# A change to a kernel

A Trainium2 kernel in Tile for eight cores. Each change is traced through the code before it is run; then its result is given, and at the end why.

## The inputs

From the reference program:

~~~python
kernel_name = 'mk_seq_postln_d2_jaxref_r8_3eb1c5'
~~~

The reference program's inputs, by name, type and shape, before any split over the cores:

~~~text
L0_attn_x: bfloat16 [16, 256, 128]
L0_attn_norm_scale: bfloat16 [128]
L0_attn_wq: bfloat16 [128, 16, 64]
L0_attn_wk: bfloat16 [128, 16, 64]
L0_attn_wv: bfloat16 [128, 16, 64]
L0_attn_w_out: bfloat16 [16, 64, 128]
L0_attn_b_out: bfloat16 [128]
L0_ffn_router_w: bfloat16 [128, 8]
L0_ffn_router_b: bfloat16 [8]
L0_ffn_sw1: bfloat16 [128, 256]
L0_ffn_sb1: bfloat16 [256]
L0_ffn_sw2: bfloat16 [256, 128]
L0_ffn_sb2: bfloat16 [128]
L0_ffn_rw1: bfloat16 [8, 128, 256]
L0_ffn_rb1: bfloat16 [8, 256]
L0_ffn_rw2: bfloat16 [8, 256, 128]
L0_ffn_rb2: bfloat16 [8, 128]
L1_attn_Wqkv: bfloat16 [384, 128]
L1_attn_Wproj: bfloat16 [128, 128]
L1_attn_bproj: bfloat16 [128]
L1_ffn_router_w: bfloat16 [8, 128]
L1_ffn_w1: bfloat16 [8, 512, 128]
L1_ffn_w2: bfloat16 [8, 128, 512]
~~~

## The kernel

This version passes the check below.

~~~python
import random
import concourse.bass as bass
import concourse.tile as tile
from concourse import mybir
from concourse.masks import make_identity
F32 = mybir.dt.float32
BF = mybir.dt.bfloat16
ALU = mybir.AluOpType
ACT = mybir.ActivationFunctionType
AX = mybir.AxisListType
LAT = {
    ("P", "P"): 0, ("V", "V"): 127, ("A", "A"): 180, ("G", "G"): 110,
    ("P", "V"): 197, ("P", "A"): 197, ("P", "G"): 197,
    ("V", "P"): 160, ("V", "A"): 130, ("V", "G"): 155,
    ("A", "P"): 160, ("A", "V"): 141, ("A", "G"): 155,
    ("G", "P"): 130, ("G", "V"): 80, ("G", "A"): 100,
}
SWITCH = 1300
TRIALS = 100
class Plan:
    def __init__(self, banks, ready=None, tag=""):
        self.tag, self.group = tag, 0
        self.spread, self.jitter = 6000, 300
        self.cls, self.limits = {}, {}
        self.ops, self.writer, self.readers = [], {}, {}
        self.banks = {c: [None] * n for c, n in banks.items()}
        self.kind, self.users = {}, {}
        self.ready = ready or {}
        self.view = {}
    def op(self, alts, r=(), w=(), ps=(), new=None, table=None, acc=None):
        if isinstance(alts, tuple):
            alts = [alts]
        i = len(self.ops)
        deps, t0 = set(), 0
        for k in list(r) + list(ps):
            if k in self.writer:
                deps.update(self.writer[k])
            t0 = max(t0, self.ready.get(k, 0))
            self.readers.setdefault(k, []).append(i)
        for k in w:
            deps.update(self.readers.get(k, ()))
            deps.update(self.writer.get(k, ()))
            self.writer[k], self.readers[k] = [i], []
        if acc:
            deps.add(self.writer[acc][0])
            self.writer[acc].append(i)
            ps = list(ps) + [acc]
        if new:
            self.kind[new[0]] = new[1]
            self.users[new[0]] = []
            self.writer[new[0]] = [i]
            ps = list(ps) + [new[0]]
        for k in set(ps):
            self.users[k].append(i)
        deps.discard(i)
        self.ops.append((alts, sorted(deps), new, set(ps), table, t0, self.group))
        return i
    def simulate(self, seed):
        ops, n, prio = self.ops, len(self.ops), self.prio[:]
        if seed:
            rnd = random.Random(seed)
            group = {}
            for i in range(n):
                g = ops[i][6]
                if g not in group:
                    group[g] = rnd.uniform(-1, 1) * self.spread
                prio[i] += group[g] + rnd.uniform(-1, 1) * self.jitter
        need = [len(o[1]) for o in ops]
        live = [i for i in range(n) if not need[i]]
        fin, eng, free_at = [0] * n, [None] * n, {}
        now = {"P": 0, "V": 0, "A": 0, "G": 0}
        left = {k: len(u) for k, u in self.users.items()}
        pool = {c: [(0, j) for j in range(len(b))] for c, b in self.banks.items()}
        inuse = {c: 0 for c in self.limits}
        table, held, order = None, {}, []
        clock = Clock()
        data = [None] * n
        for _ in range(n):
            best = None
            for i in live:
                alts, deps, new, ps, tb, t0, _g = ops[i]
                if data[i] is None:
                    data[i] = [max([t0] + [fin[d] + LAT[eng[d], e] for d in deps]) for (e, c, _) in alts]
                bank_t = 0
                if new:
                    c = new[1]
                    cl = self.cls.get(c, c)
                    if not pool[cl] or (c in inuse and inuse[c] >= self.limits[c]):
                        continue
                    if c in inuse and any(sum(inuse[x] for x in pairs if x != c) + (inuse[c] if c in pairs else 0) + 1 > 7 for pairs in (("H", "Y"), ("Y", "M")) if c in pairs):
                        continue
                    bank_t = min(pool[cl])[0]
                for a, (e, c, _) in enumerate(alts):
                    st = max(data[i][a], bank_t, now[e])
                    pen = SWITCH if e == "A" and tb and table and tb != table else 0
                    key = (st + pen, -prio[i], c)
                    if best is None or key < best[0]:
                        best = (key, i, a, st, pen)
            if best is None:
                return 1e9, None
            _, i, a, st, pen = best
            alts, deps, new, ps, tb, t0, _g = ops[i]
            e, c, fn = alts[a]
            live.remove(i)
            if e == "P":
                c = clock.run(st, c)
            eng[i], fin[i] = e, st + c + pen
            now[e] = fin[i]
            if e == "A" and tb:
                table = tb
            bank = None
            if new:
                cl = self.cls.get(new[1], new[1])
                f = min(pool[cl])
                pool[cl].remove(f)
                bank = held[new[0]] = (cl, f[1])
                if new[1] in inuse:
                    inuse[new[1]] += 1
            for k in ps:
                left[k] -= 1
                free_at[k] = max(free_at.get(k, 0), fin[i])
                if not left[k]:
                    pool[held[k][0]].append((free_at[k] + 200, held[k][1]))
                    if self.kind[k] in inuse:
                        inuse[self.kind[k]] -= 1
            for j in succ_done(self.succ[i], need):
                live.append(j)
            order.append((i, a, bank))
        return max(fin), order
    def solve(self, trials):
        ops, n = self.ops, len(self.ops)
        self.succ = [[] for _ in range(n)]
        for i, o in enumerate(ops):
            for d in o[1]:
                self.succ[d].append(i)
        self.prio = [0] * n
        for i in reversed(range(n)):
            e, c, _ = ops[i][0][0]
            self.prio[i] = c + max((self.prio[j] + LAT[e, ops[j][0][0][0]] for j in self.succ[i]), default=0)
        best = min((self.simulate(seed) for seed in range(trials)), key=lambda r: r[0])
        print("PLANLEN", best[0], "crit", max(self.prio))
        return best[1]
    def emit(self, trials=1):
        for i, a, bank in self.solve(trials):
            alts, _, new, _, _, _, _ = self.ops[i]
            if new:
                self.view[new[0]] = self.banks[bank[0]][bank[1]]
            alts[a][2]()
def succ_done(succ, need):
    for j in succ:
        need[j] -= 1
        if not need[j]:
            yield j
class Clock:
    WINDOW, ENTRY = 3413.0, 3060.0
    def __init__(self):
        self.cols, self.streak = {}, {-1: 0}
    def state(self, k):
        if k not in self.streak:
            prev = self.state(k - 1)
            self.streak[k] = prev + 1 if self.cols.get(k - 1, 0) >= self.ENTRY else 0
        return self.streak[k]
    def run(self, t, ns, count=True):
        k = int(t // self.WINDOW)
        s = self.state(k)
        d = ns * (1.95 / 1.2 if s == 0 else 1.95 / 2.4 if s == 1 else 1)
        if count:
            self.cols[k] = self.cols.get(k, 0) + ns * 1.95
        return d
def mm(n):
    return max(27.0, n * 0.513)
def pe(n, c):
    return n * mm(c)
def dve(n, two=False, ptr=0):
    return n * (0.52 if two else 1.04) + 65 + 60 * ptr
def act(n, ptr=0, sb=False):
    return n * 0.833 + (93 if sb else 50) + 93 * ptr
def input_shard_spec():
    return {"L0_attn_x": (("core_a", "core_b", "hbm"), None, None)}
def kernel(tc, ins, outs):
    nc = tc.nc
    out = outs[0]
    ins = {k: v[tuple(slice(None) for _ in v.shape)] for k, v in ins.items()}
    V, S, G, T, SY = nc.vector, nc.scalar, nc.gpsimd, nc.tensor, nc.sync
    with (
        tc.sbuf_pool(name="wts", bufs=1) as wp,
        tc.sbuf_pool(name="act", bufs=1) as ap,
    ):
        x_sb = ap.tile([128, 2, 2, 128], BF, name="x_sb")
        SY.dma_start(out=x_sb[:], in_=ins["L0_attn_x"].rearrange("b (p t) d -> p b t d", t=2))
        wq = wp.tile([128, 1024], BF, name="wq")
        wk = wp.tile([128, 1024], BF, name="wk")
        wv = wp.tile([128, 1024], BF, name="wv")
        S.dma_start(out=wq[:], in_=ins["L0_attn_wq"].rearrange("d h e -> d (h e)"))
        nsc = wp.tile([128, 1], BF, name="nsc")
        SY.dma_start(out=nsc[:], in_=ins["L0_attn_norm_scale"].unsqueeze(1))
        SY.dma_start(out=wk[:], in_=ins["L0_attn_wk"].rearrange("d h e -> d (h e)"))
        SY.dma_start(out=wv[:], in_=ins["L0_attn_wv"].rearrange("d h e -> d (h e)"))
        wo = wp.tile([128, 8, 128], BF, name="wo")
        SY.dma_start(out=wo[:], in_=ins["L0_attn_w_out"].rearrange("h e d -> (h e) d").rearrange("(t p) d -> p t d", p=128))
        hf4 = wp.tile([128, 4], F32, name="hf4")
        G.memset(hf4[:], -0.5)
        ident = wp.tile([128, 128], BF, name="ident")
        make_identity(nc, ident[:])
        rt0 = wp.tile([128, 8], BF, name="rt0")
        SY.dma_start(out=rt0[:], in_=ins["L0_ffn_router_w"])
        w1a = wp.tile([128, 9, 256], BF, name="w1a")
        SY.dma_start(out=w1a[:, 0, :], in_=ins["L0_ffn_sw1"])
        SY.dma_start(out=w1a[:, 1:9, :], in_=ins["L0_ffn_rw1"].rearrange("e d h -> d e h"))
        w2a = wp.tile([128, 9, 2, 128], BF, name="w2a")
        SY.dma_start(out=w2a[:, 0, :, :], in_=ins["L0_ffn_sw2"].rearrange("(t p) d -> p t d", p=128))
        SY.dma_start(out=w2a[:, 1:9, :, :], in_=ins["L0_ffn_rw2"].rearrange("e (t p) d -> p e t d", p=128))
        b1b = wp.tile([128, 18], BF, name="b1b")
        SY.dma_start(out=b1b[:, 0:2], in_=ins["L0_ffn_sb1"].rearrange("(t p) -> p t", p=128), allow_slow_non_contiguous=True)
        SY.dma_start(out=b1b[:, 2:18], in_=ins["L0_ffn_rb1"].rearrange("e (t p) -> p (e t)", p=128), allow_slow_non_contiguous=True)
        one0 = wp.tile([128, 128], BF, name="one0")
        bias = wp.tile([128, 128 + 128 + 8], BF, name="bias")
        rb2 = wp.tile([128, 128], BF, name="rb2")
        V.memset(one0[:], 0.0)
        V.memset(one0[0:1, :], 1.0)
        V.memset(bias[:], 0.0)
        V.memset(rb2[:], 0.0)
        SY.dma_start(out=bias[0:1, 0:128], in_=ins["L0_attn_b_out"].unsqueeze(0))
        SY.dma_start(out=bias[0:1, 128:256], in_=ins["L1_attn_bproj"].unsqueeze(0))
        SY.dma_start(out=bias[0:1, 256:264], in_=ins["L0_ffn_router_b"].unsqueeze(0))
        SY.dma_start(out=rb2[0:8, :], in_=ins["L0_ffn_rb2"])
        SY.dma_start(out=rb2[8:9, :], in_=ins["L0_ffn_sb2"].unsqueeze(0))
        wqkvT = wp.tile([128, 384], BF, name="wqkvT")
        SY.dma_start_transpose(out=wqkvT[:], in_=ins["L1_attn_Wqkv"])
        wpT = wp.tile([128, 128], BF, name="wpT")
        SY.dma_start_transpose(out=wpT[:], in_=ins["L1_attn_Wproj"])
        rt1n = wp.tile([8, 128], BF, name="rt1n")
        SY.dma_start(out=rt1n[:], in_=ins["L1_ffn_router_w"])
        w1b = wp.tile([128, 8, 512], BF, name="w1b")
        SY.dma_start_transpose(out=w1b[:].rearrange("p e h -> p (e h)"), in_=ins["L1_ffn_w1"].rearrange("e h d -> (e h) d"))
        w2b = wp.tile([128, 4, 8, 128], BF, name="w2b")
        w2flat = ins["L1_ffn_w2"].rearrange("e d h -> (e d) h")
        for ht in range(4):
            SY.dma_start_transpose(out=w2b[:, ht, :, :].rearrange("p e d -> p (e d)"), in_=w2flat[:, ht * 128:(ht + 1) * 128])
        hT = ap.tile([128, 2, 256], BF, name="hT")
        hb = ap.tile([128, 4, 128], BF, name="hb")
        nscf = wp.tile([128, 1], F32, name="nscf")
        b1f = wp.tile([128, 18], F32, name="b1f")
        rt1 = wp.tile([128, 8], BF, name="rt1")
        wqkvP = wp.tile([128, 384], BF, name="wqkvP")
        qT = ap.tile([128, 8, 2, 256], BF, name="qT")
        kT = ap.tile([128, 8, 2, 256], BF, name="kT")
        v0 = ap.tile([128, 2, 2, 16, 65], BF, name="v0")
        NP = 6
        pbuf = [ap.tile([128, 2, 2, 256], BF, name=f"p{i}") for i in range(NP)]
        o_sbs = [ap.tile([128, 2, 16, 64], BF, name=f"o_sb{b}") for b in range(2)]
        oTs = [ap.tile([128, 8, 256], BF, name=f"oT{b}") for b in range(2)]
        rza = ap.tile([128, 2, 8, 2, 2], F32, name="rza")
        xs = {}
        for n in (1, 2, 3):
            for b in range(2):
                xs[n, b] = (
                    ap.tile([128, 2, 128], BF, name=f"x{n}h{b}"),
                    ap.tile([128, 2, 128], BF, name=f"x{n}l{b}"),
                    ap.tile([128, 256], BF, name=f"x{n}hT{b}"),
                    ap.tile([128, 256], BF, name=f"x{n}lT{b}"),
                )
        x4 = [ap.tile([128, 2, 128], BF, name=f"x4{b}") for b in range(2)]
        wt0 = ap.tile([128, 2, 2, 128], BF, name="wt0")
        qkvs = {(b, t): ap.tile([128, 400], BF, name=f"qkv{b}{t}") for b in range(2) for t in range(2)}
        def small(shape, name, dt=F32):
            return ap.tile([128] + shape, dt, name=name)
        yss = {(b, t): small([128], f"ys{b}{t}") for b in range(2) for t in range(2)}
        x32s = {(b, t): small([128], f"x32{b}{t}") for b in range(2) for t in range(2)}
        zs = [small([2, 8, 128], f"z{b}", BF) for b in range(2)]
        prs = [small([16, 16, 8], f"pr{t}", BF) for t in range(2)]
        pr2s = [small([16, 9, 16], f"pr2{t}", BF) for t in range(2)]
        g3s = [[small([2, 256], f"g3{b}{i}", BF) for i in range(8)] for b in range(2)]
        bfv = lambda ps: ps.bitcast(BF)
        A = Plan(
            {"H": 2, "M": 4},
            ready={"x": 2300, "nsc": 3200, "wq": 3400, "wk": 4200, "wv": 5000, "wo": 6000},
        )
        def layernorm(P, yn, n, b, t, final=False):
            nm = f"{n}{b}{t}" + P.tag
            st, mv, ve, rstd = small([6], "st" + nm), small([2], "mv" + nm), small([1], "ve" + nm), small([1], "rstd" + nm)
            y = lambda: P.view[yn][:, 0:128]
            P.op(("V", 198, lambda: V.bn_stats(out=st[:], in_=y())), ps=[yn], w=["st" + nm])
            P.op(("V", 75, lambda: V.bn_aggr(out=mv[:], in_=st[:])), r=["st" + nm], w=["mv" + nm])
            P.op(("V", 69, lambda: V.tensor_scalar(ve[:], mv[:, 1:2], 1e-5, None, op0=ALU.add)), r=["mv" + nm], w=["ve" + nm])
            P.op(("G", 505, lambda: G.tensor_tensor(out=rstd[:], in0=ve[:], in1=hf4[:, 0:1], op=ALU.pow)), r=["ve" + nm], w=["rstd" + nm])
            ys = yss[b, t]
            P.op(("A", 157, lambda: S.copy(out=ys[:], in_=y())), ps=[yn], w=[f"ys{b}{t}"])
            norm = lambda dst: V.tensor_scalar(dst, ys[:], mv[:, 0:1], rstd[:], op0=ALU.subtract, op1=ALU.mult)
            if final:
                P.op(("V", 250, lambda: norm(x4[b][:, t, :])), r=["rstd" + nm, f"ys{b}{t}"], w=[f"x4{b}{t}"])
                return
            hi, lo, hiT, loT = xs[n, b]
            c = slice(t * 128, (t + 1) * 128)
            x32 = x32s[b, t]
            P.op(("V", 250, lambda: norm(hi[:, t, :])), r=["rstd" + nm, f"ys{b}{t}"], w=["xh" + nm])
            transp(P, hi[:, t, :], hiT[:, c], "xh" + nm, "xhT" + nm)
            P.op(("V", 250, lambda: norm(x32[:])), r=["rstd" + nm, f"ys{b}{t}"], w=[f"x32{b}{t}"])
            P.op(("G", 381, lambda: G.tensor_tensor(out=lo[:, t, :], in0=x32[:], in1=hi[:, t, :], op=ALU.subtract)), r=[f"x32{b}{t}", "xh" + nm], w=["xl" + nm])
            if n != 2:
                transp(P, lo[:, t, :], loT[:, c], "xl" + nm, "xlT" + nm)
        def transp(P, src, dst, rk, wk_):
            pn = "tp" + wk_
            tp = lambda: bfv(P.view[pn])[:, 0:128]
            P.op(("P", 107, lambda: T.transpose(tp(), src, ident[:])), r=[rk], new=(pn, "M"))
            P.op([("V", 131, lambda: V.tensor_copy(out=dst, in_=tp())), ("A", 157, lambda: S.copy(out=dst, in_=tp()))], ps=[pn], w=[wk_])
        ss, rs = small([4], "ss"), small([4], "rs")
        for t in range(4):
            junk = small([128], f"junk{t}", BF)
            A.op(("A", 250, lambda t=t, junk=junk: S.activation(junk[:], x_sb[:, t // 2, t % 2, :], ACT.Square, accum_out=ss[:, t:t + 1])), r=["x"], w=[f"ss{t}"], table="exp")
        A.op(("V", 71, lambda: V.tensor_scalar(ss[:], ss[:], 1.0 / 128, 1e-6, op0=ALU.mult, op1=ALU.add)), r=[f"ss{t}" for t in range(4)], w=["ss"])
        A.op(("G", 983, lambda: G.tensor_tensor(out=rs[:], in0=ss[:], in1=hf4[:], op=ALU.pow)), r=["ss"], w=["rs"])
        A.op(("V", 70, lambda: V.tensor_copy(out=nscf[:], in_=nsc[:])), r=["nsc"], w=["nscf"])
        for b in range(2):
            for t2 in range(2):
                t = 2 * b + t2
                A.op(("V", 163, lambda b=b, t2=t2, t=t: V.tensor_scalar(hb[:, t, :], x_sb[:, b, t2, :], rs[:, t:t + 1], None, op0=ALU.mult)), r=["rs"], w=[f"hb{t}"])
                pn = f"htp{t}"
                A.op(("P", 107, lambda t=t, pn=pn: T.transpose(bfv(A.view[pn])[:, 0:128], hb[:, t, :], ident[:])), r=[f"hb{t}"], new=(pn, "M"))
                A.op(("V", 200, lambda b=b, t2=t2, pn=pn: V.tensor_scalar(hT[:, b, t2 * 128:(t2 + 1) * 128], bfv(A.view[pn])[:, 0:128], nscf[:], None, op0=ALU.mult)), r=["nscf"], ps=[pn], w=[f"hT{t}"])
        HT = [f"hT{t}" for t in range(4)]
        def const(P, cost, fn, w):
            P.op(("G", cost, fn), w=w)
        def proj(hp, which):
            w, dst, key = {"q": (wq, qT, "wq"), "k": (wk, kT, "wk")}[which]
            pn = f"pj{which}{hp}"
            A.op(("P", mm(512), lambda: T.matmul(A.view[pn], lhsT=w[:, hp * 128:(hp + 1) * 128], rhs=hT[:].rearrange("p b t -> p (b t)"), start=True, stop=True)), r=HT + [key], new=(pn, "M"))
            d = dst[:, hp, :, :].rearrange("p b t -> p (b t)")
            A.op([("V", dve(512), lambda: V.tensor_copy(out=d, in_=A.view[pn])), ("A", act(512), lambda: S.copy(out=d, in_=A.view[pn]))], ps=[pn], w=[f"{which}{hp}"])
        def proj_v(b, hf, t2):
            pn = f"pv{b}{hf}{t2}"
            A.op(("P", mm(512), lambda: T.matmul(A.view[pn], lhsT=hT[:, b, t2 * 128:(t2 + 1) * 128], rhs=wv[:, hf * 512:(hf + 1) * 512], start=True, stop=True)), r=[f"hT{2 * b + t2}", "wv"], new=(pn, "M"))
            d = v0[:, b, t2, hf * 8:(hf + 1) * 8, 0:64]
            src = lambda: A.view[pn].rearrange("p (h e) -> p h e", e=64)
            A.op([("V", dve(512), lambda: V.tensor_copy(out=d, in_=src())), ("A", act(512), lambda: S.copy(out=d, in_=src()))], ps=[pn], r=["v1s"], w=[f"v{b}{hf}{t2}"])
        def attn_pair(b, hp):
            sn, on = f"s{b}{hp}", f"o{b}{hp}"
            i = b * 8 + hp
            p, pk = pbuf[i % NP], f"p{i % NP}"
            def scores():
                s_ps = A.view[sn].rearrange("p (j k q) -> p j k q", j=2, k=2)
                for kt in range(2):
                    for j in range(2):
                        T.matmul(s_ps[:, j, kt, :], lhsT=kT[64 * j:64 * j + 64, hp, b, kt * 128:(kt + 1) * 128], rhs=qT[64 * j:64 * j + 64, hp, b, :], start=True, stop=True)
            def pv():
                o_ps = A.view[on][:, 0:260].rearrange("p (q j e) -> p q j e", q=2, j=2)
                for j in range(2):
                    for qt in range(2):
                        for kt in range(2):
                            T.matmul(o_ps[:, qt, j, :], lhsT=p[:, j, kt, qt * 128:(qt + 1) * 128], rhs=v0[:, b, kt, 2 * hp + j, :], start=kt == 0, stop=kt == 1)
            rz = rza[:, b, hp, :, :]
            ov = lambda: A.view[on][:, 0:260].rearrange("p (q j e) -> p q j e", q=2, j=2)
            A.op(("P", 440, scores), r=[f"q{hp}", f"k{hp}"], new=(sn, "H"))
            A.op(("A", act(1024), lambda: S.activation(p[:].rearrange("p j k q -> p (j k q)"), A.view[sn], ACT.Exp, scale=0.125)), ps=[sn], w=[pk], table="exp")
            A.op(("P", 330, pv), r=[pk, f"v{b}{hp // 4}0", f"v{b}{hp // 4}1"], new=(on, "M"))
            A.op(("V", 90, lambda: V.reciprocal(out=rz, in_=ov()[:, :, :, 64])), ps=[on], w=[f"rz{b}{hp}"])
            A.op(("V", 340, lambda: V.tensor_tensor(out=o_sbs[b][:, :, 2 * hp:2 * hp + 2, :], in0=ov()[:, :, :, 0:64], in1=rz.unsqueeze(3).to_broadcast([128, 2, 2, 64]), op=ALU.mult)), r=[f"rz{b}{hp}"], ps=[on], w=[f"os{b}{hp}"])
        def attn_out(P, b):
            ov = o_sbs[b][:].rearrange("p q h e -> p q (h e)")
            oT = oTs[b]
            for c in range(4):
                pn = f"ot{b}{c}"
                def tr(c=c, pn=pn):
                    ps = bfv(P.view[pn]).rearrange("p (c q) -> p c q", q=256)
                    for cc in range(2):
                        for qt in range(2):
                            T.transpose(ps[:, cc, qt * 128:(qt + 1) * 128], ov[:, qt, (2 * c + cc) * 128:(2 * c + cc + 1) * 128], ident[:])
                src = lambda pn=pn: bfv(P.view[pn])[:, 0:512].rearrange("p (c q) -> p c q", q=256)
                P.op(("P", 4 * 70, tr), r=[f"os{b}{2 * c}", f"os{b}{2 * c + 1}"], new=(pn, "M"))
                P.op([("V", dve(512, True), lambda c=c, src=src: V.tensor_copy(out=oT[:, 2 * c:2 * c + 2, :], in_=src())), ("A", act(512), lambda c=c, src=src: S.copy(out=oT[:, 2 * c:2 * c + 2, :], in_=src()))], ps=[pn], w=[f"oT{b}{c}"])
            for t in range(2):
                yn = f"y0{b}{t}"
                def mmy(t=t, yn=yn):
                    y = P.view[yn][:, 0:128]
                    T.matmul(y, lhsT=ident[:], rhs=x_sb[:, b, t, :], start=True, stop=False)
                    T.matmul(y, lhsT=one0[:], rhs=bias[:, 0:128], start=False, stop=False)
                    for c in range(8):
                        T.matmul(y, lhsT=oT[:, c, t * 128:(t + 1) * 128], rhs=wo[:, c, :], start=False, stop=c == 7)
                P.op(("P", pe(10, 128), mmy), r=[f"oT{b}{c}" for c in range(4)] + ["wo"], new=(yn, "M"))
                layernorm(P, yn, 1, b, t)
        const(A, 300, lambda: G.memset(v0[:, :, :, :, 64:65], 1.0), ["v1s"])
        for hp in range(8):
            proj(hp, "q")
            proj(hp, "k")
            if hp in (0, 3):
                proj_v(0, hp // 3, 0)
                proj_v(0, hp // 3, 1)
            attn_pair(0, hp)
        for hf in range(2):
            for t2 in range(2):
                proj_v(1, hf, t2)
        for hp in range(8):
            attn_pair(1, hp)
        attn_out(A, 0)
        B = Plan({"*": 8})
        B.cls = {"H": "*", "Y": "*", "M": "*"}
        B.limits = {"H": 4, "Y": 4, "M": 4}
        def router(P, n, b, rw, has_b, wts, wk_):
            nm = f"{n}{b}"
            pn = "rt" + nm
            ps = lambda: P.view[pn][:, 0:16].rearrange("p (t e) -> p t e", e=8)
            hiT, loT = xs[n, b][2:]
            def logits():
                for t in range(2):
                    c = slice(t * 128, (t + 1) * 128)
                    T.matmul(ps()[:, t, :], lhsT=hiT[:, c], rhs=rw[:], start=True, stop=False)
                    if has_b:
                        T.matmul(ps()[:, t, :], lhsT=one0[:], rhs=bias[:, 256:264], start=False, stop=False)
                    T.matmul(ps()[:, t, :], lhsT=loT[:, c], rhs=rw[:], start=False, stop=True)
            f = {k: small([2, 8], k + nm) for k in ("lg", "m8", "dl", "th", "den", "e8", "mk", "em")}
            sm, rsm = small([2], "sm" + nm), small([2], "rsm" + nm)
            P.op(("P", 170, logits), r=[f"x{a}T{nm}{t}" for a in "hl" for t in range(2)] + ["rt1"], new=(pn, "M"))
            def v(cost, fn, r, w, eng="V"):
                P.op((eng, cost, fn), r=[k + nm for k in r], w=[w + nm])
            P.op(("V", 81, lambda: V.tensor_copy(out=f["lg"][:], in_=ps())), ps=[pn], w=["lg" + nm])
            def top():
                for t in range(2):
                    V.max(out=f["m8"][:, t, :], in_=f["lg"][:, t, :])
            v(154, top, ["lg"], "m8")
            v(85, lambda: V.tensor_tensor(out=f["dl"][:], in0=f["lg"][:], in1=f["m8"][:, :, 0:1].to_broadcast([128, 2, 8]), op=ALU.subtract), ["lg", "m8"], "dl")
            v(107, lambda: S.activation(f["th"][:], f["dl"][:], ACT.Tanh, scale=0.5), ["dl"], "th", "A")
            v(85, lambda: V.tensor_tensor(out=f["mk"][:], in0=f["lg"][:], in1=f["m8"][:, :, 1:2].to_broadcast([128, 2, 8]), op=ALU.is_ge), ["lg", "m8"], "mk")
            v(77, lambda: V.tensor_scalar(f["den"][:], f["th"][:], -1.0, 1.0, op0=ALU.mult, op1=ALU.add), ["th"], "dn")
            v(169, lambda: V.reciprocal(out=f["den"][:], in_=f["den"][:]), ["dn"], "den")
            v(85, lambda: V.scalar_tensor_tensor(out=f["e8"][:], in0=f["th"][:], scalar=1.0, in1=f["den"][:], op0=ALU.add, op1=ALU.mult), ["th", "den"], "e8")
            v(85, lambda: V.tensor_reduce(out=sm[:], in_=f["e8"][:], axis=AX.X, op=ALU.add), ["e8"], "sm")
            v(81, lambda: V.reciprocal(out=rsm[:], in_=sm[:]), ["sm"], "rsm")
            v(85, lambda: V.tensor_tensor(out=f["em"][:], in0=f["e8"][:], in1=f["mk"][:], op=ALU.mult), ["e8", "mk"], "em")
            P.op(("V", 85, lambda: V.tensor_tensor(out=wts, in0=f["em"][:], in1=rsm[:].unsqueeze(2).to_broadcast([128, 2, 8]), op=ALU.mult)), r=["em" + nm, "rsm" + nm], w=[wk_])
        def second(P, n, b, gs, w2, wts, wk_, z, extra, extra_r, final=False):
            nm = f"{n}{b}"
            nh = len(w2[0])
            def step(e):
                for t in range(2):
                    yn = f"yp{nm}{e // 4}{t}"
                    g = [gs(e, ht) for ht in range(nh)]
                    def two(e=e, t=t, yn=yn, g=g):
                        for ht in range(nh):
                            T.matmul(P.view[yn][:, (e % 4) * 128:(e % 4 + 1) * 128], lhsT=g[ht][0][:, t * 128:(t + 1) * 128], rhs=w2[e][ht], start=ht == 0, stop=ht == nh - 1)
                    rk = [x[1] for x in g]
                    if e % 4 == 0:
                        P.op(("P", pe(nh, 128), two), r=rk + ([f"z{b}0{t}"] if e else []), new=(yn, "Y"))
                    else:
                        P.op(("P", pe(nh, 128), two), r=rk, acc=yn)
                    if e % 4 == 3:
                        gr = e // 4
                        P.op(("V", 602, lambda t=t, gr=gr, yn=yn: V.tensor_tensor(out=z[:, t, 4 * gr:4 * gr + 4, :], in0=P.view[yn].rearrange("p (e d) -> p e d", e=4), in1=wts[:, t, 4 * gr:4 * gr + 4].unsqueeze(2).to_broadcast([128, 4, 128]), op=ALU.mult)), r=[wk_], ps=[yn], w=[f"z{b}{gr}{t}"])
            def finish():
                for t in range(2):
                    yn = f"y{nm}{t}"
                    def mix(t=t, yn=yn):
                        y = P.view[yn][:, 0:128]
                        T.matmul(y, lhsT=ident[:], rhs=xs[n, b][0][:, t, :], start=True, stop=False)
                        T.matmul(y, lhsT=ident[:], rhs=xs[n, b][1][:, t, :], start=False, stop=False)
                        extra(y, t)
                        for e in range(8):
                            T.matmul(y, lhsT=ident[:], rhs=z[:, t, e, :], start=False, stop=e == 7)
                    P.op(("P", pe(10 + len(extra_r(t)), 128), mix), r=[f"xl{nm}{t}", f"z{b}0{t}", f"z{b}1{t}"] + extra_r(t), new=(yn, "M"))
                    layernorm(P, yn, n + 1, b, t, final)
            return step, finish
        def l0_ffn(P, b):
            xT = xs[1, b][2]
            wts = wt0[:, b, :, 0:8]
            wk_ = f"wt0{b}"
            g = small([18, 256], f"g0{b}", BF)
            z = zs[b]
            wT = small([256], f"wT{b}", BF)
            router(P, 1, b, rt0, True, wts, wk_)
            def extra(y, t):
                T.matmul(y, lhsT=wT[:, t * 128:(t + 1) * 128], rhs=rb2[:], start=False, stop=False)
                for ht in range(2):
                    T.matmul(y, lhsT=g[:, ht, t * 128:(t + 1) * 128], rhs=w2a[:, 0, ht, :], start=False, stop=False)
            step, finish = second(P, 1, b, lambda e, ht: (g[:, 2 + 2 * e + ht, :], f"g0{b}{2 + 2 * e + ht}"), [[w2a[:, 1 + e, ht, :] for ht in range(2)] for e in range(8)], wts, wk_, z, extra, lambda t: [f"wT{b}{t}", f"g0{b}0", f"g0{b}1"])
            for e in range(9):
                pn = f"h1{b}{e}"
                def h1(e=e, pn=pn):
                    for i in range(2):
                        T.matmul(P.view[pn][:, i * 256:(i + 1) * 256], lhsT=w1a[:, e, i * 128:(i + 1) * 128], rhs=xT[:], start=True, stop=True)
                P.op(("P", pe(2, 256), h1), r=[f"xhT1{b}{t}" for t in range(2)], new=(pn, "H"))
                for i in range(2):
                    u = 2 * e + i
                    P.op(("A", act(256, 1), lambda u=u, i=i, pn=pn: S.activation(g[:, u, :], P.view[pn][:, i * 256:(i + 1) * 256], ACT.Gelu, bias=b1f[:, u:u + 1])), ps=[pn], w=[f"g0{b}{u}"], table="gelu")
                if e:
                    step(e - 1)
            for t in range(2):
                transp(P, wt0[:, b, t, :], wT[:, t * 128:(t + 1) * 128], wk_, f"wT{b}{t}")
            finish()
        def l1_ffn(P, b):
            xT = xs[3, b][2]
            wts = small([2, 8], f"wts1{b}")
            wk_ = f"wts1{b}"
            z = zs[b]
            router(P, 3, b, rt1, False, wts[:], wk_)
            gk = {}
            step, finish = second(P, 3, b, lambda e, ht: (gk[e, ht // 2][:, ht % 2, :], f"g3{b}{(2 * e + ht // 2) % 8}"), [[w2b[:, ht, e, :] for ht in range(4)] for e in range(8)], wts, wk_, z, lambda y, t: None, lambda t: [], final=True)
            for e in range(8):
                for h2 in range(2):
                    pn = f"h3{b}{e}{h2}"
                    def h1(e=e, h2=h2, pn=pn):
                        for i in range(2):
                            ht = 2 * h2 + i
                            T.matmul(P.view[pn][:, i * 256:(i + 1) * 256], lhsT=w1b[:, e, ht * 128:(ht + 1) * 128], rhs=xT[:], start=True, stop=True)
                    i3 = (2 * e + h2) % 8
                    g = g3s[b][i3]
                    gk[e, h2] = g
                    P.op(("P", pe(2, 256), h1), r=[f"xhT3{b}{t}" for t in range(2)], new=(pn, "H"))
                    P.op(("A", act(512), lambda g=g, pn=pn: S.activation(g[:].rearrange("p i q -> p (i q)"), P.view[pn], ACT.Gelu)), ps=[pn], w=[f"g3{b}{i3}"], table="gelu")
                step(e)
            finish()
        def l1_attn(P, b):
            for t in range(2):
                nm = f"{b}{t}"
                c = slice(t * 128, (t + 1) * 128)
                qkv = qkvs[b, t]
                qn, sn, on, yn = "qk" + nm, "sc" + nm, "o1" + nm, "y2" + nm
                P.op(("P", mm(384), lambda c=c, qn=qn: T.matmul(P.view[qn][:, 0:384], lhsT=xs[2, b][2][:, c], rhs=wqkvP[:], start=True, stop=True)), r=["xhT2" + nm, "wqkvP"], new=(qn, "M"))
                P.op(("A", act(384), lambda qkv=qkv, qn=qn: S.copy(out=qkv[:, 0:384], in_=P.view[qn][:, 0:384])), r=["qkvo"], ps=[qn], w=["qkv" + nm])
                q = qkv[:, 0:128].rearrange("p (h c) -> p h c", c=8)
                k = qkv[:, 128:256].rearrange("p (h c) -> p h c", c=8)
                vv = qkv[:, 256:400].rearrange("p (c h) -> p c h", h=16)
                pr = prs[t]
                mx, dl, p, rz = small([16], "mx" + nm), small([16, 16], "dl1" + nm), small([16, 16], "pa" + nm, BF), small([16], "rzb" + nm)
                pr2 = pr2s[t]
                o_sb, oT = small([128], "o1s" + nm, BF), small([128], "o1T" + nm, BF)
                HS = 12
                for (e, h0, h1, cost) in (("V", 0, HS, dve(HS * 128, True)), ("G", HS, 16, (16 - HS) * 128 * 1.95 + 80)):
                    E = V if e == "V" else G
                    n = h1 - h0
                    P.op((e, cost, lambda E=E, pr=pr, q=q, k=k, h0=h0, h1=h1, n=n: E.tensor_tensor(out=pr[:, h0:h1], in0=q[:, h0:h1].unsqueeze(2).to_broadcast([128, n, 16, 8]), in1=k.unsqueeze(1).to_broadcast([128, n, 16, 8]), op=ALU.mult)), r=["qkv" + nm], w=[f"pr{e}{t}"])
                sc = lambda sn=sn: P.view[sn][:, 0:256]
                def dot(pr=pr, sc=sc):
                    for d in range(8):
                        T.matmul(sc(), lhsT=ident[:], rhs=pr[:, :, :, d].rearrange("p h g -> p (h g)"), start=d == 0, stop=d == 7)
                P.op(("P", pe(8, 256), dot), r=[f"prV{t}", f"prG{t}"], new=(sn, "M"))
                sc3 = lambda sc=sc: sc().rearrange("p (h g) -> p h g", g=16)
                P.op(("V", 331, lambda mx=mx, sc3=sc3: V.tensor_reduce(out=mx[:], in_=sc3(), axis=AX.X, op=ALU.max)), ps=[sn], w=["mx" + nm])
                P.op(("V", 335, lambda mx=mx, dl=dl, sc3=sc3: V.tensor_tensor(out=dl[:], in0=sc3(), in1=mx[:].unsqueeze(2).to_broadcast([128, 16, 16]), op=ALU.subtract)), r=["mx" + nm], ps=[sn], w=["dl1" + nm])
                P.op(("A", 307, lambda p=p, dl=dl: S.activation(p[:], dl[:], ACT.Exp, scale=0.125)), r=["dl1" + nm], w=["pa" + nm], table="exp")
                for (e, h0, h1, cost) in (("V", 0, HS, dve(HS * 144, True)), ("G", HS, 16, (16 - HS) * 144 * 1.95 + 80)):
                    E = V if e == "V" else G
                    n = h1 - h0
                    P.op((e, cost, lambda E=E, pr2=pr2, p=p, vv=vv, h0=h0, h1=h1, n=n: E.tensor_tensor(out=pr2[:, h0:h1], in0=p[:, h0:h1].unsqueeze(2).to_broadcast([128, n, 9, 16]), in1=vv.unsqueeze(1).to_broadcast([128, n, 9, 16]), op=ALU.mult)), r=["pa" + nm, "qkv" + nm], w=[f"pr2{e}{t}"])
                def wsum(pr2=pr2, on=on):
                    for g in range(16):
                        T.matmul(P.view[on][:, 0:144], lhsT=ident[:], rhs=pr2[:, :, :, g].rearrange("p h c -> p (h c)"), start=g == 0, stop=g == 15)
                P.op(("P", pe(16, 144), wsum), r=[f"pr2V{t}", f"pr2G{t}"], new=(on, "M"))
                o3 = lambda on=on: P.view[on][:, 0:144].rearrange("p (h c) -> p h c", c=9)
                P.op(("V", 165, lambda rz=rz, o3=o3: V.reciprocal(out=rz[:], in_=o3()[:, :, 8])), ps=[on], w=["rzb" + nm])
                P.op(("V", 202, lambda rz=rz, o3=o3, o_sb=o_sb: V.tensor_tensor(out=o_sb[:].rearrange("p (h c) -> p h c", c=8), in0=o3()[:, :, 0:8], in1=rz[:].unsqueeze(2).to_broadcast([128, 16, 8]), op=ALU.mult)), r=["rzb" + nm], ps=[on], w=["o1s" + nm])
                transp(P, o_sb[:], oT[:], "o1s" + nm, "o1T" + nm)
                def outp(t=t, yn=yn, oT=oT):
                    y = P.view[yn][:, 0:128]
                    T.matmul(y, lhsT=ident[:], rhs=xs[2, b][0][:, t, :], start=True, stop=False)
                    T.matmul(y, lhsT=ident[:], rhs=xs[2, b][1][:, t, :], start=False, stop=False)
                    T.matmul(y, lhsT=one0[:], rhs=bias[:, 128:256], start=False, stop=False)
                    T.matmul(y, lhsT=oT[:], rhs=wpT[:], start=False, stop=True)
                P.op(("P", pe(4, 128), outp), r=["o1T" + nm, "xl2" + nm], new=(yn, "M"))
                layernorm(P, yn, 3, b, t)
        def wperm():
            wsrc = wqkvT[:].rearrange("p (h x c) -> p x h c", h=16, x=3)
            G.tensor_copy(out=wqkvP[:, 0:256].rearrange("p (x h c) -> p x h c", x=2, c=8), in_=wsrc[:, 0:2, :, :])
            G.tensor_copy(out=wqkvP[:, 256:384].rearrange("p (c h) -> p h c", c=8), in_=wsrc[:, 2, :, :])
        def router1():
            T.transpose(bfv(A.view["r1"])[:, 0:8], rt1n[:], ident[0:8, 0:8])
        A.ready.update({"rt1n": 18000, "wqkvT": 18000, "b1b": 18000})
        A.op(("G", 900, wperm), r=["wqkvT"], w=["wqkvP"])
        A.op(("P", 60, router1), r=["rt1n"], new=("r1", "M"))
        A.op(("V", 70, lambda: V.tensor_copy(out=rt1[:], in_=bfv(A.view["r1"])[:, 0:8])), ps=["r1"], w=["rt1"])
        A.op(("V", 80, lambda: V.tensor_copy(out=b1f[:], in_=b1b[:])), r=["b1b"], w=["b1f"])
        def memsets():
            G.memset(wt0[:], 0.0)
            G.memset(wt0[:, :, :, 8:9], 1.0)
            for b in range(2):
                for t in range(2):
                    G.memset(qkvs[b, t][:, 384:400], 1.0)
        A.op(("G", 700, memsets), r=["rs"], w=["wt0s"])
        for i, (part, b) in enumerate(((attn_out, 1), (l0_ffn, 0), (l0_ffn, 1), (l1_attn, 0), (l1_attn, 1), (l1_ffn, 0), (l1_ffn, 1))):
            B.group = i
            part(B, b)
        clip, off, bad = small([64], "clip"), small([64], "off"), small([1], "bad", BF)
        flag = ap.tile([1, 1], mybir.dt.int32, name="flag")
        ones = wp.tile([128, 1], BF, name="ones")
        rzf = rza[:].rearrange("p b h q j -> p (b h q j)")
        A.op(("G", 40, lambda: G.memset(ones[:], 1.0)), r=["rs"], w=["ones"])
        A.op(("V", 132, lambda: V.tensor_scalar(clip[:], rzf, 1e-25, 1e25, op0=ALU.max, op1=ALU.min)), r=[f"rz{b}{h}" for b in range(2) for h in range(8)], w=["clip"])
        A.op(("V", 132, lambda: V.tensor_tensor(out=off[:], in0=clip[:], in1=rzf, op=ALU.not_equal)), r=["clip"], w=["off"])
        A.op(("V", 132, lambda: V.tensor_reduce(out=bad[:], in_=off[:], axis=AX.X, op=ALU.max)), r=["off"], w=["bad"])
        A.op(("P", 30, lambda: T.matmul(A.view["bad"][0:1, 0:1], lhsT=bad[:], rhs=ones[:], start=True, stop=True)), r=["bad", "ones"], new=("bad", "M"))
        A.op(("V", 67, lambda: V.tensor_copy(out=flag[:], in_=A.view["bad"][0:1, 0:1])), ps=["bad"], w=["flag"])
        def emit(P, width, trials=1):
            with tc.psum_pool(name="ps", bufs=1) as psp:
                for c, x in P.banks.items():
                    P.banks[c] = [psp.tile([128, width[c]], F32, name=f"bank{width[c]}{i}")[:] for i in range(len(x))]
                P.emit(trials)
        def fallback():
            qf, kf = (x[:].rearrange("p h b q -> p (h b q)") for x in (qT, kT))
            vf = v0[:].rearrange("p b k h e -> p (b k h e)")
            with tc.psum_pool(name="psf", bufs=2) as pf, tc.sbuf_pool(name="sbf", bufs=2) as sf:
                for b in range(2):
                    of = o_sbs[b][:].rearrange("p q h e -> p (q h e)")
                    with tc.For_i(0, 8) as hp:
                        qc, kc = sf.tile([128, 256], BF, name="qc"), sf.tile([128, 256], BF, name="kc")
                        vc, oc = sf.tile([128, 2, 130], BF, name="vc"), sf.tile([128, 2, 128], BF, name="oc")
                        V.tensor_copy(out=qc[:], in_=qf[:, bass.ds(hp * 512 + b * 256, 256)])
                        V.tensor_copy(out=kc[:], in_=kf[:, bass.ds(hp * 512 + b * 256, 256)])
                        for kt in range(2):
                            V.tensor_copy(out=vc[:, kt, :], in_=vf[:, bass.ds(hp * 130 + (b * 2 + kt) * 1040, 130)])
                        for j in range(2):
                            for qt in range(2):
                                r = slice(64 * j, 64 * j + 64)
                                sc = pf.tile([128, 256], F32, name="sc")
                                T.matmul(sc[:], lhsT=qc[r, qt * 128:(qt + 1) * 128], rhs=kc[r, :], start=True, stop=True)
                                m = sf.tile([128, 1], F32, name="m")
                                V.tensor_reduce(out=m[:], in_=sc[:], axis=AX.X, op=ALU.max)
                                V.tensor_scalar(m[:], m[:], -0.125, None, op0=ALU.mult)
                                p = sf.tile([128, 256], BF, name="p")
                                S.activation(p[:], sc[:], ACT.Exp, scale=0.125, bias=m[:])
                                pt = pf.tile([128, 2, 128], BF, name="pt")
                                pT = sf.tile([128, 2, 128], BF, name="pT")
                                for kt in range(2):
                                    T.transpose(pt[:, kt, :], p[:, kt * 128:(kt + 1) * 128], ident[:])
                                V.tensor_copy(out=pT[:], in_=pt[:])
                                o = pf.tile([128, 65], F32, name="o")
                                for kt in range(2):
                                    T.matmul(o[:], lhsT=pT[:, kt, :], rhs=vc[:, kt, 65 * j:65 * j + 65], start=kt == 0, stop=kt == 1)
                                rz = sf.tile([128, 1], F32, name="rz")
                                V.reciprocal(out=rz[:], in_=o[:, 64:65])
                                V.tensor_scalar(oc[:, qt, 64 * j:64 * j + 64], o[:, 0:64], rz[:], None, op0=ALU.mult)
                        for qt in range(2):
                            V.tensor_copy(out=of[:, bass.ds(hp * 128 + qt * 1024, 128)], in_=oc[:, qt, :])
            F = Plan({"M": 4}, tag="f")
            attn_out(F, 0)
            emit(F, {"M": 512})
        with tc.manual_schedule():
            emit(A, {"H": 1024, "M": 512}, TRIALS)
        rv = nc.values_load(flag[:], min_val=0, max_val=128, skip_runtime_bounds_check_because="a count of partitions")
        with tc.If(rv > 0):
            fallback()
        with tc.manual_schedule():
            emit(B, {"*": 512}, TRIALS)
        for b in range(2):
            every = ap.tile([128, 8, 256], BF, name=f"every{b}")
            with tc.collective(replica_groups=[list(range(8))], shared_outs=[every[:]], sems=1) as cc:
                (recv,) = cc.sems
                cc.remote_dma_broadcast_einops(every[:], x4[b][:].rearrange("p t d -> p (t d)"), remote_sem=recv, repeat="R p f -> S p R f")
                cc.wait_inc(recv, 16, acquire=[every[:]])
            SY.dma_start(out=out[:, :, :].rearrange("(r b) (p t) d -> p b r t d", b=2, t=2)[:, b, :, :, :], in_=every[:].rearrange("p r (t d) -> p r t d", t=2))
~~~

## The check

Each version is built for the chip and then run in the instruction-level simulator with its race detector on. The run must end, and the outputs must be finite and agree with the reference within bounds. A version can fail by a data race, a semaphore race, a deadlock, NaN or inf, wrong values, a read of memory that it has not written, or a refusal by the build. The simulator fills memory that was never written with NaN and refuses most reads of bytes that still belong to an earlier tile. Tile gives a tile its slot at its first write; tiles of one tag take their slots in the order in which the code first writes them, while other ready work may be reordered; a deadlock over slots is found when the kernel is built. The race detector takes semaphore waits and drains, with what follows from them, as order. Queue order serves between TensorE's matmuls and transposes, except in the row-tile case below; on another engine it does not order a compute instruction's write after an earlier compute instruction's read, whatever the distance. It also counts as data races, when nothing orders them, two engines on one PSUM bank and 32-partition quadrant, reads included; two matmuls from different row tiles of one tiling mode into one bank and quadrant; and two Pool instructions in which different Q7 cores both read or both write the same 16 partitions, the cores being counted from each operand's start partition. A wait on an engine's compute instruction covers its earlier compute instructions. Most reads of SBUF or PSUM bytes last written under another tensor's name are refused, padding included.

## Change 1, to the kernel above

~~~diff
--- before.py
+++ after.py
@@ -17,6 +17,7 @@
 }
 SWITCH = 1300
 TRIALS = 100
+WARM = 44
 class Plan:
     def __init__(self, banks, ready=None, tag=""):
         self.tag, self.group = tag, 0
@@ -391,9 +392,8 @@
                 proj_v(1, hf, t2)
         for hp in range(8):
             attn_pair(1, hp)
-        attn_out(A, 0)
-        B = Plan({"*": 8})
-        B.cls = {"H": "*", "Y": "*", "M": "*"}
+        B = Plan({"X": 8})
+        B.cls = {"H": "X", "Y": "X", "M": "X"}
         B.limits = {"H": 4, "Y": 4, "M": 4}
         def router(P, n, b, rw, has_b, wts, wk_):
             nm = f"{n}{b}"
@@ -458,32 +458,35 @@
                     P.op(("P", pe(10 + len(extra_r(t)), 128), mix), r=[f"xl{nm}{t}", f"z{b}0{t}", f"z{b}1{t}"] + extra_r(t), new=(yn, "M"))
                     layernorm(P, yn, n + 1, b, t, final)
             return step, finish
-        def l0_ffn(P, b):
-            xT = xs[1, b][2]
-            wts = wt0[:, b, :, 0:8]
-            wk_ = f"wt0{b}"
-            g = small([18, 256], f"g0{b}", BF)
-            z = zs[b]
-            wT = small([256], f"wT{b}", BF)
-            router(P, 1, b, rt0, True, wts, wk_)
+        g0 = [small([18, 256], f"g0{b}", BF) for b in range(2)]
+        wTs = [small([256], f"wT{b}", BF) for b in range(2)]
+        def l0_router(P, b):
+            router(P, 1, b, rt0, True, wt0[:, b, :, 0:8], f"wt0{b}")
+        def l0_hidden(P, b, e):
+            xT, g, pn = xs[1, b][2], g0[b], f"h1{b}{e}"
+            def h1():
+                for i in range(2):
+                    T.matmul(P.view[pn][:, i * 256:(i + 1) * 256], lhsT=w1a[:, e, i * 128:(i + 1) * 128], rhs=xT[:], start=True, stop=True)
+            P.op(("P", pe(2, 256), h1), r=[f"xhT1{b}{t}" for t in range(2)], new=(pn, "H"))
+            for i in range(2):
+                u = 2 * e + i
+                P.op(("A", act(256, 1), lambda u=u, i=i: S.activation(g[:, u, :], P.view[pn][:, i * 256:(i + 1) * 256], ACT.Gelu, bias=b1f[:, u:u + 1])), ps=[pn], w=[f"g0{b}{u}"], table="gelu")
+        def l0_ffn(P, b, first=0):
+            g, wT = g0[b], wTs[b]
+            if not first:
+                l0_router(P, b)
             def extra(y, t):
                 T.matmul(y, lhsT=wT[:, t * 128:(t + 1) * 128], rhs=rb2[:], start=False, stop=False)
                 for ht in range(2):
                     T.matmul(y, lhsT=g[:, ht, t * 128:(t + 1) * 128], rhs=w2a[:, 0, ht, :], start=False, stop=False)
-            step, finish = second(P, 1, b, lambda e, ht: (g[:, 2 + 2 * e + ht, :], f"g0{b}{2 + 2 * e + ht}"), [[w2a[:, 1 + e, ht, :] for ht in range(2)] for e in range(8)], wts, wk_, z, extra, lambda t: [f"wT{b}{t}", f"g0{b}0", f"g0{b}1"])
+            step, finish = second(P, 1, b, lambda e, ht: (g[:, 2 + 2 * e + ht, :], f"g0{b}{2 + 2 * e + ht}"), [[w2a[:, 1 + e, ht, :] for ht in range(2)] for e in range(8)], wt0[:, b, :, 0:8], f"wt0{b}", zs[b], extra, lambda t: [f"wT{b}{t}", f"g0{b}0", f"g0{b}1"])
             for e in range(9):
-                pn = f"h1{b}{e}"
-                def h1(e=e, pn=pn):
-                    for i in range(2):
-                        T.matmul(P.view[pn][:, i * 256:(i + 1) * 256], lhsT=w1a[:, e, i * 128:(i + 1) * 128], rhs=xT[:], start=True, stop=True)
-                P.op(("P", pe(2, 256), h1), r=[f"xhT1{b}{t}" for t in range(2)], new=(pn, "H"))
-                for i in range(2):
-                    u = 2 * e + i
-                    P.op(("A", act(256, 1), lambda u=u, i=i, pn=pn: S.activation(g[:, u, :], P.view[pn][:, i * 256:(i + 1) * 256], ACT.Gelu, bias=b1f[:, u:u + 1])), ps=[pn], w=[f"g0{b}{u}"], table="gelu")
+                if e >= first:
+                    l0_hidden(P, b, e)
                 if e:
                     step(e - 1)
             for t in range(2):
-                transp(P, wt0[:, b, t, :], wT[:, t * 128:(t + 1) * 128], wk_, f"wT{b}{t}")
+                transp(P, wt0[:, b, t, :], wT[:, t * 128:(t + 1) * 128], f"wt0{b}", f"wT{b}{t}")
             finish()
         def l1_ffn(P, b):
             xT = xs[3, b][2]
@@ -574,9 +577,16 @@
                 for t in range(2):
                     G.memset(qkvs[b, t][:, 384:400], 1.0)
         A.op(("G", 700, memsets), r=["rs"], w=["wt0s"])
-        for i, (part, b) in enumerate(((attn_out, 1), (l0_ffn, 0), (l0_ffn, 1), (l1_attn, 0), (l1_attn, 1), (l1_ffn, 0), (l1_ffn, 1))):
+        EARLY = 4
+        def early(P):
+            attn_out(P, 0)
+            l0_router(P, 0)
+            for e in range(EARLY):
+                l0_hidden(P, 0, e)
+        for i, (part, b) in enumerate(((attn_out, 1), (lambda P, b: l0_ffn(P, b, EARLY), 0), (l0_ffn, 1), (l1_attn, 0), (l1_attn, 1), (l1_ffn, 0), (l1_ffn, 1))):
             B.group = i
             part(B, b)
+        early(A)
         clip, off, bad = small([64], "clip"), small([64], "off"), small([1], "bad", BF)
         flag = ap.tile([1, 1], mybir.dt.int32, name="flag")
         ones = wp.tile([128, 1], BF, name="ones")
@@ -590,7 +600,7 @@
         def emit(P, width, trials=1):
             with tc.psum_pool(name="ps", bufs=1) as psp:
                 for c, x in P.banks.items():
-                    P.banks[c] = [psp.tile([128, width[c]], F32, name=f"bank{width[c]}{i}")[:] for i in range(len(x))]
+                    P.banks[c] = [psp.tile([128, width[c]], F32, name=f"bank{c}{i}")[:] for i in range(len(x))]
                 P.emit(trials)
         def fallback():
             qf, kf = (x[:].rearrange("p h b q -> p (h b q)") for x in (qT, kT))
@@ -628,16 +638,20 @@
                                 V.tensor_scalar(oc[:, qt, 64 * j:64 * j + 64], o[:, 0:64], rz[:], None, op0=ALU.mult)
                         for qt in range(2):
                             V.tensor_copy(out=of[:, bass.ds(hp * 128 + qt * 1024, 128)], in_=oc[:, qt, :])
-            F = Plan({"M": 4}, tag="f")
-            attn_out(F, 0)
-            emit(F, {"M": 512})
+            F = Plan({"M": 4, "H": 2}, tag="f")
+            early(F)
+            emit(F, {"M": 512, "H": 512})
+        with tc.psum_pool(name="psw", bufs=1) as pw:
+            idle = pw.tile([128, 128], F32, name="idle")
+            for _ in range(WARM):
+                T.matmul(idle[:], lhsT=one0[:], rhs=one0[:], start=True, stop=True)
         with tc.manual_schedule():
             emit(A, {"H": 1024, "M": 512}, TRIALS)
         rv = nc.values_load(flag[:], min_val=0, max_val=128, skip_runtime_bounds_check_because="a count of partitions")
         with tc.If(rv > 0):
             fallback()
         with tc.manual_schedule():
-            emit(B, {"*": 512}, TRIALS)
+            emit(B, {"X": 512}, TRIALS)
         for b in range(2):
             every = ap.tile([128, 8, 256], BF, name=f"every{b}")
             with tc.collective(replica_groups=[list(range(8))], shared_outs=[every[:]], sems=1) as cc:
~~~

### Trace

1. Hunks in order.
 - `WARM = 44`: a constant.
 - `attn_out(A, 0)` leaves its place; plan B's class `"*"` becomes `"X"`, still 8 banks.
 - `l0_ffn` is split into `l0_router`, `l0_hidden` and a remainder; `g0` and `wTs` are allocated once, outside.
 - `early(A)` registers attn_out 0, the router of b=0 and hidden units e=0..3 in plan A, after the memsets. B gets `l0_ffn(P, b, EARLY)` for b=0.
 - Bank names become `bank{c}{i}`.
 - The fallback runs `early(F)` with banks M 4 and H 2, all 512 wide.
 - 44 matmuls go into PSUM tile `idle` from a pool closed before plan A.
 - `emit(B, {"X": 512}, TRIALS)`.

2. Indices of the split. `l0_hidden` e=0..3 writes `g[:, 0..7]` in A. In B the loop e=0..8 runs hidden for e=4..8 (`g` 8..17) and `step(e - 1)` for 0..7. Step 0 reads `g[:, 2]`, `g[:, 3]`, written by hidden e=1 in A. Step 3 reads 8 and 9, written by hidden e=4, registered just before it. Step 7 reads 16 and 17, from e=8. `extra` reads g 0 and 1, from hidden e=0. Each index has one writer in a normal run. For b=1, `first=0` gives the old sequence with `l0_router` in B.

3. Closures. `h1` in `l0_hidden` sees its own call's `pn`, `e`, `xT`; the Gelu lambda binds `u=u, i=i`. `extra` takes `g, wT` per call. No late binding shifts.

4. Do B's missing plan dependencies matter? Keys such as `g002` have no writer in `B.writer`, so the plan has no edge. All of A is emitted before B, so program order is right, and Tile generates the semaphores from tile accesses.

5. Program order inside A matters more, because Tile honours the emitted order. Two accesses have no plan edge. First: `G.memset(wt0[:], 0.0)` under key `wt0s`, and the router's final multiply into `wt0[:, 0, :, 0:8]` under key `wt00`. Could the memset be emitted last and clear the weights? `simulate` picks the smallest `(st + pen, -prio, c)`. The memset needs only `rs`: squares end near 3300, `ss` near 3500, `rs` near 4650. Its start is then about 4760 on an otherwise idle G. The router weights need attn_out 0 and logits, beyond 15000. Jitter alters only `prio` directly, not `st`. The memset is emitted first under every seed.

6. Second: the Gelu reads `b1f[:, u:u + 1]`, yet the op has no `r=["b1f"]`. The writer, `V.tensor_copy(out=b1f[:], in_=b1b[:])`, has `ready` 18000. Could a Gelu be emitted before it? That would read unwritten bytes. Gelu times: hT is ready past 6000. Before b=0 ends, 16 q/k evacuations and at least 4 v evacuations at about 597 on V, 8 pairs at 430 on V, and 8 exps at 903 on A must run. That is about 22600 ns over two engines, so about 17300 at the earliest. Then come transposes and copies (about 900), `mmy` (513 + 197), bn_stats through pow and norm (about 1600), transpose and copy (about 600), and h1 (526 + 197). The first Gelu starts near 21000 to 22000, and its key also carries the 1300 switch from the exp table.

7. Can b1f lose ties on V that long? Its start is `max(18000, now[V])` and its priority is low, so it goes at the first V gap after 18000. By then q and k evacuations are done, since b=0's pairs needed every `hp`. What remains is b=1: about 430 ns of V work per 903 ns exp, a few v evacuations, and the layernorm chain, whose V steps wait 127 ns on each other and about 740 on G. Gaps occur several times within some 3000 ns, and the cost is 80. It is emitted first on these numbers, by a margin rather than by an edge. The step stays the weakest point, estimated and not absolute.

8. Other reads of `early(A)`. The router lists `rt1`, written by an op registered before, so that edge exists although `rt0` is the weight. `xhT100` and `xlT100` are written by `transp` in `layernorm`. `rt0`, `bias`, `w1a` and `one0` are filled before emission.

9. PSUM in A. H tiles are 1024 wide (two banks each) and M has four: 8 banks. Hidden writes columns 0..511 and the Gelus read exactly those, so stale columns are never read. An H tile goes back after both Gelus; `scores` reuse is ordered by the reads of the tile. If two hidden tiles hold both H slots, the next Gelu pays the switch and frees one; no cycle.

10. The warm-up. `idle` takes 512 bytes per partition in one bank, released before `ps` opens. Its 44 writes are TensorE on TensorE, whose matmuls, the Trainium skill says, start and complete in program order. The score matmuls use 64-row tiles in possibly the same bank. They wait for q copies that waited for projection matmuls issued after `idle`, so a wait covers the earlier ones. `one0` is written by V memsets. The operands are bf16 and the output fp32.

11. Bank names. F has M and H both at width 512; the old name by width would have given both classes `bank5120`. With `{c}` they are `bankM0` and `bankH0`, six banks, after `psf` has closed. No two classes share a slot.

12. Router tile names in F. `layernorm` appends `P.tag`, but `router` makes `lg10`, `m810` and so on in A and again in F, in a pool with `bufs=1`. Is that a slot deadlock? All accessors of A's `lg10` are emitted in A, before the If. F's tiles are made inside `fallback`, first written there, and neither A's nor B's lambdas touch them. B does not call the router for (1, 0). The earlier tile can always be released first. If the names are separate slots, the growth is under 1 KiB.

13. If the branch is taken, F rewrites oT0, x1, `wt0[:, 0, :, 0:8]` and g 0..7 from corrected `o_sbs`, and column 8 of `wt0` remains 1. If not, A's values stand. Either way B reads complete data.

14. Forecast: no certain fault was found. The riskiest new access is the Gelu's read of `b1f` without a plan edge, closed by the start-time key with `"b1b": 18000` against a Gelu near 21000. The `wt0` memset is closed by its start near 4760. A pass is expected, with a small risk of an unwritten read.

Verdict before the run: it passes the check (chance of passing: 83 in 100).

### Result

The version passed the check.

## Why change 1 passed

A near version deadlocked:

~~~text
concourse.bass_interp.DeadlockException: Deadlock detected!
Tile bank5120_1096 (needed by I-1124, InstMatmult from kernel.py::469) is waiting for a slot of tag 'bank5120' (without tag= or offset=, a tile's tag is its name) of pool 'ps' (bufs=1); all of that tag's slots are held by bank5120_1092.
If the tiles on a line above must be live at the same time, raise bufs= for their tag or give some of them another tag.
Core 0, ins I-1125, InstMatmult from kernel.py::469 deadlocked waiting for instruction I-1124, InstMatmult from kernel.py::469 to start in instruction I-1125
[cut]
~~~

From that version to this one:

~~~diff
--- before.py
+++ after.py
@@ -393,6 +393,6 @@
         for hp in range(8):
             attn_pair(1, hp)
-        B = Plan({"*": 8})
-        B.cls = {"H": "*", "Y": "*", "M": "*"}
+        B = Plan({"X": 8})
+        B.cls = {"H": "X", "Y": "X", "M": "X"}
         B.limits = {"H": 4, "Y": 4, "M": 4}
         def router(P, n, b, rw, has_b, wts, wk_):
@@ -601,5 +601,5 @@
             with tc.psum_pool(name="ps", bufs=1) as psp:
                 for c, x in P.banks.items():
-                    P.banks[c] = [psp.tile([128, width[c]], F32, name=f"bank{width[c]}{i}")[:] for i in range(len(x))]
+                    P.banks[c] = [psp.tile([128, width[c]], F32, name=f"bank{c}{i}")[:] for i in range(len(x))]
                 P.emit(trials)
         def fallback():
@@ -652,5 +652,5 @@
             fallback()
         with tc.manual_schedule():
-            emit(B, {"*": 512}, TRIALS)
+            emit(B, {"X": 512}, TRIALS)
         for b in range(2):
             every = ap.tile([128, 8, 256], BF, name=f"every{b}")
~~~

The easiest place to break is `emit`, which allocates every PSUM bank of a plan by name in a pool with `bufs=1`. A tile without `tag=` or `offset=` takes its name as tag, as the message says, so two tiles of one name in this `bufs=1` pool share one slot.

The fallback plan is now `F = Plan({"M": 4, "H": 2}, tag="f")` with both widths 512. Under `bank{width[c]}{i}`, M bank 0 and H bank 0 would both be `bank5120`, and M bank 1 and H bank 1 both `bank5121`. The message shows this: `bank5120_1096` waits for a slot of tag `bank5120` held by `bank5120_1092`. Plan F interleaves both classes (M for transposes, `mmy` and logits, H for `h1`), and the deadlock means that the first tile still has accesses to come when the second is first written; line 469 is the matmul of `h1`, so the waiting tile is H's.

With `bank{c}{i}` the six names are `bankM0` to `bankM3`, `bankH0` and `bankH1`, six distinct one-bank slots of eight. Plan A never collided, since its widths 1024 and 512 differ, and the former F had class M alone. The rename of `"*"` to `"X"` only changes B's names to `bankX0` and so on. The rule comes from the message.

On a chip. No chip run of this version is shown, and a pass in the simulator leaves that open.

The trace in hindsight. Step 11 decided it: it names the `bank5120` clash and, of the six distinct names, `bankM0` and `bankH0`.

False words: step 8 has `rt0`, `bias`, `w1a` and `one0` "filled before emission". Their loads and memsets are only issued before it in program order; Tile's tile dependencies supply the waits. Step 6 counts "16 q/k evacuations and at least 4 v evacuations": both figures hold, and 20 × 597 + 8 × 430 + 8 × 903 is 22604, half about 11300; added to 6000 this gives 17300. That is not "the earliest", since an evacuation placed on A costs 477 and not 597. `mmy` enters the plan at `pe(10, 128)`, 657 and not 513, and `h1` at `pe(2, 256)`, 263 and not 526; the estimate of 21000 to 22000 moves little.

Steps 6 and 7 rest on an estimate of the planner's order; the pass settles that no `b1f` or `wt0` access was misordered in this run. Step 12 leaves the naming of reused tiles open; the build's pass settles that it does not deadlock. Whether the branch was taken is not shown, so the pass says nothing of the fallback's values. Step 13 is false there: in F `layernorm` writes the key `xhT100f`, while `h1` and `logits` read `xhT100`, so plan F has no edge from the new x1 to them. `h1` is ready at the start of F and is emitted before that x1 is written, so g 0..7 come from A's old x1, and no edge holds the router back either.

To carry over. To carry over, when a plan gains a second class of banks in a `bufs=1` pool, write out the generated tile names: without `tag=` or `offset=`, two tiles with one name share one slot, and if they must be live at the same time the build deadlocks.
